# A change to a kernel

A Trainium2 kernel in raw Bass. Each change is traced through the code before it is run; then its result is given, and at the end why.

## The inputs

From the reference program:

~~~python
kernel_name = 'mk_seq_preln_d1_jaxref_r8_da3bb0'
~~~

The reference program's inputs, by name, type and shape:

~~~text
L0_attn_x: float32 [8, 512, 128]
L0_attn_Wq: float32 [128, 128]
L0_attn_bq: float32 [128]
L0_attn_Wk: float32 [128, 128]
L0_attn_bk: float32 [128]
L0_attn_Wv: float32 [128, 128]
L0_attn_bv: float32 [128]
L0_attn_Wo: float32 [128, 128]
L0_attn_bo: float32 [128]
L0_ffn_Wg_s: float32 [256, 128]
L0_ffn_Wu_s: float32 [256, 128]
L0_ffn_Wd_s: float32 [128, 256]
L0_ffn_Wg: float32 [8, 256, 128]
L0_ffn_Wu: float32 [8, 256, 128]
L0_ffn_Wd: float32 [8, 128, 256]
L0_ffn_Wr: float32 [8, 128]
L0_ffn_rb: float32 [8]
~~~

## The kernel

This version passes the check below. Parts that the changes do not touch are left out, as marked.

~~~python
from contextlib import ExitStack
import numpy as np
import concourse.bass as bass
from concourse import mybir
ALU = mybir.AluOpType
ACT = mybir.ActivationFunctionType
F32 = mybir.dt.float32
F16 = mybir.dt.float16
U32 = mybir.dt.uint32
P = 128
ROWS, SEQ, DM = 8, 512, 128
HEADS, DK = 16, 8
GROUPS, PER = 4, 4
TT = SEQ // P
EXP, HID, CH = 9, 256, 2
ROUTED = EXP - 1
PAD = ROUTED + 6
EPS = 1e-5
GRID = 256.0
MAGIC = 1.5 * 2.0 ** 31
KSCALE = 16.0
QSCALE = (GRID / KSCALE) * 30.0 / (np.sqrt(DK) * 2.0 * np.pi)
SIN_SCALE = -float(np.nextafter(np.float32(2.0 * np.pi / GRID), np.float32(0.0)))
XSCALE, WSCALE = 256.0, 64.0
UNSCALE = 1.0 / (XSCALE * WSCALE)
# ... lines 26 to 42 stand in the diff
SROUNDS = [u - VROUNDS[u] for u in range(HALVES + 1)]
def sine_attention_moe_kernel(nc, x, wq, bq, wk, bk, wv, bv, wo, bo, wgu, wd, wr, rb, ident, out):
    with ExitStack() as ctx:
        def sb(name, shape, dt=F32):
            return ctx.enter_context(nc.sbuf_tensor(name, shape, dt))
# ... lines 48 to 51 left out
        score = [ps(f"score{i}", [P, 2, SEQ]) for i in range(2)]
        o_ps = ps("o_ps", [P, SEQ])
        g_ps = ps("g_ps", [P, SEQ])
        u_ps = ps("u_ps", [P, SEQ])
        d_ps = ps("d_ps", [P, SEQ])
# ... lines 57 to 63 left out
        wgu_hi = sb("wgu_hi", [P, EXP * 2 * HID], F16)
        wgu_lo = sb("wgu_lo", [P, EXP * 2 * HID], F16)
        wd_s = sb("wd_s", [P, EXP, CH, DM])
        wq_s, wk_s, wv_s, wo_s, id_s = (sb(n, [P, DM]) for n in ("wq_s", "wk_s", "wv_s", "wo_s", "id_s"))
        bv_s, bo_s = sb("bv_s", [P, DM]), sb("bo_s", [P, DM])
        bq_s, bk_s, bqs, bks = (sb(n, [P, 1]) for n in ("bq_s", "bk_s", "bqs", "bks"))
        wr_s, rb_s = sb("wr_s", [P, ROUTED]), sb("rb_s", [P, ROUTED])
        stats = [sb(f"stats{i}", [P, TT, 6]) for i in range(2)]
        mv = [sb(f"mv{i}", [P, TT, 2]) for i in range(2)]
        var_eps = [sb(f"var_eps{i}", [P, TT]) for i in range(2)]
        rstd = [sb(f"rstd{i}", [P, TT]) for i in range(2)]
        xn = [sb(f"xn{i}", [P, TT, DM]) for i in range(2)]
        turn_v, turn_p = sb("turn_v", [P, 1]), sb("turn_p", [P, 1])
        minus_half = sb("minus_half", [P, TT])
        xn_t = sb("xn_t", [P, SEQ])
        qf, kf = sb("qf", [P, SEQ]), sb("kf", [P, SEQ])
# ... lines 80 to 86 stand in the diff
        acc = sb("acc", [P, TT, DM])
        logit, tanh_z = sb("logit", [P, TT, ROUTED]), sb("tanh_z", [P, TT, ROUTED])
        prob, rest = sb("prob", [P, TT, PAD]), sb("rest", [P, TT, PAD])
        top8, wanted = sb("top8", [P, TT, 8]), sb("wanted", [P, TT, 8])
        weight = sb("weight", [P, TT, ROUTED])
        q_dram = nc.dram_tensor("q_parts", (2 * P, SEQ), F16, kind="Internal").ap()
        k_dram = nc.dram_tensor("k_parts", (2 * P, SEQ), F16, kind="Internal").ap()
        ld_x0, ld_x, ld_id, ld_wqk, ld_wv, ld_small, ld_wo, ld_gu, ld_r = (
            sem(n) for n in ("ld_x0", "ld_x", "ld_id", "ld_wqk", "ld_wv", "ld_small", "ld_wo", "ld_gu", "ld_r"))
# ... lines 96 to 98 left out
        weights_split = sem("weights_split")
# ... lines 100 to 106 left out
        xt1_done, xt_ready = sem("xt1_done"), sem("xt_ready")
        q_done, k_done, v_done = sem("q_done"), sem("k_done"), sem("v_done")
        qf_ready, kf_ready, v_ready = sem("qf_ready"), sem("kf_ready"), sem("v_ready")
        q_hi_ready, k_hi_ready = sem("q_hi_ready"), sem("k_hi_ready")
        q_split, k_split = sem("q_split"), sem("k_split")
        q_stored, k_stored = sem("q_stored"), sem("k_stored")
# ... lines 113 to 118 left out
        o_ready, y_done, x1_done = sem("o_ready"), sem("y_done"), sem("x1_done")
        xt2_done, x2_ready, x2_hi_ready, x2_lo_ready = (sem(n) for n in ("xt2_done", "x2_ready", "x2_hi_ready", "x2_lo_ready"))
        r_done, logit_ready, tanh_ready = sem("r_done"), sem("logit_ready"), sem("tanh_ready")
        prob_ready, top_ready, wanted_ready, rest_ready, weight_ready = (
            sem(n) for n in ("prob_ready", "top_ready", "wanted_ready", "rest_ready", "weight_ready"))
        gate_done, up_done, gate_ready, hid_ready, down_done = (
            sem(n) for n in ("gate_done", "up_done", "gate_ready", "hid_ready", "down_done"))
        scaled_ready = sem("scaled_ready")
        acc_added = sem("acc_added")
        acc_free = sem("acc_free")
        def x_row(b):
            return x_all[:, bass.ds(b * (TT * DM), TT * DM)]
        def x_tile(b, t):
            return x_all[:, bass.ds(b * (TT * DM) + t * DM, DM)]
# ... lines 133 to 145 stand in the diff
            x_tiles = x.rearrange("b (t p) d -> p b t d", p=P)
            out_rows = out.rearrange("b (t p) d -> b p t d", p=P)
            sync.dma_start(x_row(0).rearrange("p (t d) -> p t d", t=TT), x_tiles[:, 0]).then_inc(ld_x0, 16)
            sync.dma_start(wq_s[:, :], wq).then_inc(ld_wqk, 16)
            sync.dma_start(wk_s[:, :], wk).then_inc(ld_wqk, 16)
            sync.dma_start(wv_s[:, :], wv).then_inc(ld_wv, 16)
            for b in range(1, ROWS):
                sync.dma_start(x_all[:, b * TT * DM:(b + 1) * TT * DM].rearrange("p (t d) -> p t d", t=TT),
                               x_tiles[:, b]).then_inc(ld_x, 16)
            sync.dma_start(wgu_f[:, :].rearrange("p (e c) -> p e c", e=EXP),
                           wgu.rearrange("e p c -> p e c")).then_inc(ld_gu, 16)
            sync.dma_start(wo_s[:, :], wo).then_inc(ld_wo, 16)
            sync.dma_start(wd_s[:, :, :, :], wd.rearrange("e (c p) n -> p e c n", p=P)).then_inc(acc_free, 16)
            def spread(split_count, stored_count, par, name, split, stored_, loaded, dram):
                sync.wait_ge(split, split_count)
# ... lines 161 to 165 left out
                for g in range(4):
                    if name == "q":
                        sync.dma_start(queries[par][32 * g:32 * g + 32, :, :], whole[g // 2]).then_inc(loaded, 16)
                    else:
                        for a in range(PER):
                            r = 32 * g + DK * a
                            sync.dma_start(keys[par][r:r + DK, a::PER, :], rows[g % 2, a]).then_inc(loaded, 16)
            def prepare(n, par, first):
                split_count, stored_count = held(sync, n + 1), held(sync, n * 32 + 32)
                spread(split_count, stored_count, par, "q", q_split, q_stored, q_loaded, q_dram)
                if first:
                    sync.wait_ge(zero_k, 1)
                spread(split_count, stored_count, par, "k", k_split, k_stored, k_loaded, k_dram)
            def store(j):
                row, count = held(sync, j), held(sync, j * ROUTED + ROUTED)
                sync.wait_ge(acc_added, count)
# ... lines 182 to 194 stand in the diff
                sync.wait_ge(q_stored, 32 * ROWS)
                sync.wait_ge(k_stored, 32 * ROWS)
            steps(sync, prologue, step, epilogue)
        @block.tensor
        def _(pe):
            def transposes(n, which, bank):
                pe.wait_ge(xn_ready[which], n + 1)
# ... lines 202 to 219 stand in the diff
                j, kt, pair = u // 2 // TT, u // 2 % TT, u % 2
                if u == 0:
                    pe.wait_ge(q_loaded, b * 64 + 64)
                    pe.wait_ge(k_loaded, b * 256 + 256)
                if not (first and u < 2):
                    pe.wait_ge(reduced, b * HALVES + u - 1)
                for i in range(2):
                    mm = pe.matmul(score[u % 2][:, i, :], keys[par][:, j * PER + 2 * pair + i, kt * P:(kt + 1) * P],
                                   queries[par][:, j, :], start=True, stop=True)
                mm.then_inc(scored, 1)
            def sum_values(b, par, k, first):
                j, kt = k // TT, k % TT
                pe.wait_ge(sined, b * HALVES + 2 * k + 2)
                if k == 0:
                    pe.wait_ge(v_ready, b + 1)
                    if not first:
                        pe.wait_ge(o_ready, b)
                for a in range(PER):
                    h = (j * PER + a) * 32
# ... lines 239 to 277 stand in the diff
                                   start=(c == 0 and t == 0), stop=(c == CH - 1 and t == TT - 1),
                                   skip_group_check=True)
# ... lines 280 to 332 stand in the diff
            act.dma_start(id_s[:, :], ident).then_inc(ld_id, 16)
            act.dma_start(bq_s[:, :], bq).then_inc(ld_small, 16)
            act.dma_start(bk_s[:, :], bk).then_inc(ld_small, 16)
            act.dma_start(bv_s[:, :], bv.partition_broadcast(P)).then_inc(ld_small, 16)
            act.dma_start(bo_s[:, :], bo.partition_broadcast(P)).then_inc(ld_small, 16)
            act.dma_start(rb_s[:, :], rb.partition_broadcast(P)).then_inc(ld_small, 16)
            act.dma_start(wr_s[:, :], wr).then_inc(ld_r, 16)
            def copy_xt(n, first):
# ... lines 341 to 357 stand in the diff
            def sine(b, u, first):
                k = u // 2
                act.wait_ge(reduced, b * HALVES + u + 1)
                if not (first and k < 2):
                    act.wait_ge(summed, b * UNITS + k - 1)
                act.activation(attn[k % 2][:, 2 * (u % 2):2 * (u % 2) + 2, :], phase[u % 4][:, :, :], ACT.Sin,
                               scale=SIN_SCALE).then_inc(sined, 1)
# ... lines 365 to 374 stand in the diff
            def silu(j, p):
                act.wait_ge(gate_done, j * PIECES + p + 1)
                if p >= 2:
                    act.wait_ge(hid_ready, j * PIECES + p - 1)
                act.activation(gate[p % 2][:, :], g_ps[:, :], ACT.Silu, scale=UNSCALE).then_inc(gate_ready, 1)
            def prologue():
                act.preload_act_table(ACT.Silu)
                act.wait_ge(ld_small, 80)
                act.activation(bqs[:, :], bq_s[:, :], ACT.Copy, scale=float(QSCALE)).then_inc(bias_ready, 1)
                act.activation(bks[:, :], bk_s[:, :], ACT.Copy, scale=KSCALE).then_inc(bias_ready, 1)
                act.wait_ge(bias_ready, 2)
# ... lines 386 to 423 stand in the diff
            def turn_after(signal, count):
                dve.wait_ge(signal, count)
                dve.memset(turn_v[:, :], 0.0)
            def norm_stats(n, which):
                for t in range(TT):
                    ins = dve.bn_stats(stats[which][:, t, :], x_tile(n, t))
                ins.then_inc(stats_done[which], 1)
                turn_after(stats_done[which], n + 1)
                for t in range(TT):
                    ins = dve.bn_aggr(mv[which][:, t, :], stats[which][:, t, :])
                ins.then_inc(mv_done[which], 1)
                dve.wait_ge(mv_done[which], n + 1)
                dve.tensor_scalar(var_eps[which][:, :], mv[which][:, :, 1], EPS, None, ALU.add).then_inc(var_ready[which], 1)
            def norm_apply(n, which, first):
                dve.wait_ge(rstd_ready[which], n + 1)
                if which == 0 and not first:
                    dve.wait_ge(xt1_done, n)
                for t in range(TT):
                    ins = dve.tensor_scalar(xn[which][:, t, :], x_tile(n, t), mv[which][:, t, 0:1],
                                            rstd[which][:, t:t + 1], ALU.subtract, ALU.mult)
                ins.then_inc(xn_ready[which], 1)
# ... lines 445 to 451 stand in the diff
                    ins = dve.tensor_tensor(dst, src, bias, ALU.add)
                ins.then_inc(v_ready, 1)
            def round_turns(b, u, first):
                dve.wait_ge(scored, b * HALVES + u + 1)
                if not (first and u < 4):
                    dve.wait_ge(sined, b * HALVES + u - 3)
                dve.tensor_scalar(phase[u % 4][:, :, :], score[u % 2][:, :, :], MAGIC, None, ALU.add).then_inc(rounded_v, 1)
            def reduce_turns(b, u):
                if round_on_vector(u):
                    dve.wait_ge(rounded_v, b * VROUNDS[HALVES] + VROUNDS[u] + 1)
                else:
                    dve.wait_ge(rounded_s, b * SROUNDS[HALVES] + SROUNDS[u] + 1)
                dve.scalar_tensor_tensor(out=phase[u % 4][:, :, :], in0=phase[u % 4][:, :, :], scalar=MAGIC,
                                         in1=score[u % 2][:, :, :], op0=ALU.subtract, op1=ALU.subtract).then_inc(reduced, 1)
            def residual(j):
                dve.wait_ge(y_done, j + 1)
# ... lines 468 to 480 stand in the diff
                dve.tensor_scalar(prob[:, :, 0:ROUTED], tanh_z[:, :, :], 0.5, 0.5, ALU.mult, ALU.add).then_inc(prob_ready, 1)
                turn_after(prob_ready, j + 1)
                for t in range(TT):
                    ins = dve.max(top8[:, t, :], prob[:, t, 0:ROUTED])
# ... lines 485 to 488 left out
                for t in range(TT):
# ... lines 490 to 492 left out
                dve.tensor_tensor(weight[:, :, :], prob[:, :, 0:ROUTED], rest[:, :, 0:ROUTED], ALU.subtract).then_inc(weight_ready, 1)
            def hidden(j, p):
                dve.wait_ge(up_done, j * PIECES + p + 1)
                dve.wait_ge(gate_ready, j * PIECES + p + 1)
                if p >= 2:
                    dve.wait_ge(down_done, j * PIECES + p - 1)
                dve.scalar_tensor_tensor(out=hid[p % 2][:, :], in0=u_ps[:, :], scalar=UNSCALE, in1=gate[p % 2][:, :],
                                         op0=ALU.mult, op1=ALU.mult).then_inc(hid_ready, 1)
            def weigh(j, e):
                dve.wait_ge(down_done, j * PIECES + CH * (e + 1))
                d = d_ps[:, :].rearrange("p (t n) -> p t n", t=TT)
                if e == 0:
                    dve.wait_ge(acc_free, j * 16 + 16)
                    dve.tensor_tensor(acc[:, :, :].rearrange("p t n -> p (t n)"), d_ps[:, :], x_row(j), ALU.add).then_inc(scaled_ready, 1)
                    return
                if e > 2:
                    dve.wait_ge(acc_added, j * ROUTED + e - 2)
                if e == 1:
# ... lines 511 to 522 stand in the diff
                norm_stats(0, 0)
                norm_apply(0, 0, True)
# ... lines 525 to 567 stand in the diff
            def inv_sqrt(n, which):
                pool.wait_ge(var_ready[which], n + 1)
                pool.tensor_tensor(rstd[which][:, :], var_eps[which][:, :], minus_half[:, :], ALU.pow).then_inc(rstd_ready[which], 1)
            def add_bo(n):
                pool.wait_ge(xn_ready[0], n + 1)
                row = x_row(n).rearrange("p (t d) -> p t d", t=TT)
                pool.tensor_tensor(row, row, bo_s[:, :].unsqueeze(1).broadcast_to([P, TT, DM]), ALU.add).then_inc(res_ready, 1)
            def split(n, name, full, ready, hi_ready, done, stored_, first):
                pool.wait_ge(ready, n + 1)
                if not first:
                    pool.wait_ge(stored_, n * 32)
                pool.tensor_tensor(turn_p[:, :], minus_half[:, 0:1], minus_half[:, 0:1], ALU.add)
# ... lines 580 to 596 stand in the diff
                pool.memset(prob[:, :, :], -1.0)
                pool.memset(vals[0][:, :, :], 0.0)
                pool.memset(vals[1][:, :, :], 0.0)
# ... lines 600 to 602 left out
                prepare(0, True)
                pool.wait_ge(ld_gu, 16)
                pool.tensor_scalar(wgu_f[:, :], wgu_f[:, :], WSCALE, 1.0, ALU.mult, ALU.mult).then_inc(split_step, 1)
                pool.wait_ge(split_step, 1)
# ... lines 607 to 626 stand in the diff
    import concourse.bacc as _bacc
    from concourse.bass_utils import run_bass_kernel_spmd as _run
    order = np.arange(DM).reshape(PER, GROUPS, DK).transpose(1, 0, 2).reshape(-1)
    gate = np.concatenate([np.asarray(L0_ffn_Wg_s)[None], np.asarray(L0_ffn_Wg)]).transpose(0, 2, 1)
    up = np.concatenate([np.asarray(L0_ffn_Wu_s)[None], np.asarray(L0_ffn_Wu)]).transpose(0, 2, 1)
    down = np.concatenate([np.asarray(L0_ffn_Wd_s)[None], np.asarray(L0_ffn_Wd)]).transpose(0, 2, 1)
# ... lines 633 to 648 left out
~~~

## The check

Each version is built for the chip and then run in the instruction-level simulator with its race detector on. The run must end, and the outputs must be finite and agree with the reference within bounds. A version can fail by a data race, a semaphore race, a deadlock, NaN or inf, wrong values, a read of memory that it has not written, or a refusal by the build. The simulator fills memory that was never written with NaN and refuses most reads of bytes that still belong to an earlier tile.

## Change 1, to the kernel above

~~~diff
--- before.py
+++ after.py
@@ -26,17 +26,25 @@
 HALVES = 2 * GROUPS * TT
 UNITS = HALVES // 2
 PIECES = EXP * CH
-S_COPYO, S_OUT, S_RES = 2, 3, 4
+LAG = 4
+S_COPYO, S_OUT, S_RES = 3, 3, 4
 S_APPLY2, S_XT2, S_COPYX2 = 6, 7, 8
-S_ROUTE, S_LOGIT, S_TANH, S_TOP = 9, 10, 11, 12
+S_ROUTE, S_LOGIT, S_TANH, S_TOP = 9, 10, 11, 13
 S_LN1, S_APPLY1 = 0, 2
-S_XT1, S_COPYX1, S_Q, S_COPYQ, S_K, S_COPYK, S_V, S_COPYV = 3, 4, 5, 6, 7, 8, 9, 10
-S_FFN = 11
+S_XT1, S_COPYX1, S_Q, S_COPYQ, S_K, S_COPYK, S_V, S_COPYV = 3, 4, 6, 7, 8, 9, 10, 11
+S_FFN, FIRST_PIECES = 13, 13
+LATE = {0: 13, 1: 14, 2: 15, 5: 16, 11: 17}
+LATE_SLOT = {p: s for s, p in LATE.items()}
 def piece_slot(p):
-    return S_FFN + (p * (HALVES - 2 - S_FFN)) // (PIECES - 1)
-PIECES_AT = [[p for p in range(PIECES) if piece_slot(p) == s] for s in range(HALVES)]
-DOWN_AT = [[p for p in range(PIECES) if (piece_slot(p + 1) if p + 1 < PIECES else HALVES - 1) == s]
-           for s in range(HALVES)]
+    if p < FIRST_PIECES:
+        return S_FFN + (p * (HALVES - 1 - S_FFN)) // (FIRST_PIECES - 1)
+    return HALVES + LATE_SLOT[p]
+def down_slot(p):
+    return piece_slot(p + 1) if p + 1 < PIECES else piece_slot(p) + 1
+def pieces_at(which, s):
+    return [(back, p) for back in (2, 1) for p in range(PIECES) if which(p) == s + HALVES * (back - 1)]
+PIECES_AT = [pieces_at(piece_slot, s) for s in range(HALVES)]
+DOWN_AT = [pieces_at(down_slot, s) for s in range(HALVES)]
 def round_on_vector(u):
     return u % 4 == 3
 VROUNDS = [sum(round_on_vector(x) for x in range(u)) for u in range(HALVES + 1)]
@@ -80,7 +88,8 @@
         parts = {n: sb(n, [P, SEQ], F16) for n in ("q_hi", "q_lo", "k_hi", "k_lo")}
         o_t = sb("o_t", [P, SEQ])
         x2_t = sb("x2_t", [P, SEQ])
-        x2_hi, x2_lo = sb("x2_hi", [P, SEQ], F16), sb("x2_lo", [P, SEQ], F16)
+        x2_hi = [sb(f"x2_hi{i}", [P, SEQ], F16) for i in range(2)]
+        x2_lo = [sb(f"x2_lo{i}", [P, SEQ], F16) for i in range(2)]
         gate = [sb(f"gate{i}", [P, SEQ]) for i in range(2)]
         hid = [sb(f"hid{i}", [P, SEQ]) for i in range(2)]
         scaled = [sb(f"scaled{i}", [P, TT, DM]) for i in range(2)]
@@ -133,13 +142,25 @@
         block = ctx.enter_context(nc.Block())
         def held(eng, value):
             return value if isinstance(value, int) else eng.snap(value)
+        class Has:
+            def __init__(self, b):
+                loop = not isinstance(b, int)
+                self.first = not loop and b == 0
+                self.attend = loop or b < ROWS
+                self.next = loop or b + 1 < ROWS
+                self.prev = loop or 1 <= b
+                self.prev2 = loop or 2 <= b
+            def back(self, n):
+                return self.prev if n == 1 else self.prev2
         def steps(eng, prologue, step, epilogue):
             prologue()
-            step(0, 0, True, False)
-            with eng.Fori(0, (ROWS - 2) // 2) as i:
-                step(i * 2 + 1, 1, False, False)
-                step(i * 2 + 2, 0, False, False)
-            step(ROWS - 1, 1, False, True)
+            step(0, 0, Has(0))
+            step(1, 1, Has(1))
+            with eng.Fori(0, (ROWS - 4) // 2) as i:
+                step(i * 2 + 2, 0, Has(i))
+                step(i * 2 + 3, 1, Has(i))
+            for b in range(ROWS - 2, ROWS + 1):
+                step(b, b % 2, Has(b))
             epilogue()
         @block.sync
         def _(sync):
@@ -182,13 +203,13 @@
                 sync.dma_start(out_rows[bass.ds(row, 1)].rearrange("a p t d -> p (a t) d"), acc[:, :, :]).then_inc(acc_free, 16)
             def prologue():
                 prepare(0, 0, True)
-            def step(b, par, first, last):
-                if not last:
-                    if first:
+            def step(b, par, has):
+                if has.next:
+                    if has.first:
                         sync.wait_ge(consts, 1)
-                    prepare(b + 1, 1 - par, first)
-                if not first:
-                    store(b - 1)
+                    prepare(b + 1, 1 - par, has.first)
+                if has.prev2:
+                    store(b - 2)
             def epilogue():
                 store(ROWS - 1)
                 sync.wait_ge(acc_free, 16 * ROWS + 16)
@@ -202,18 +223,26 @@
                 for t in range(TT):
                     mm = pe.transpose(bank[:, t * P:(t + 1) * P], xn[which][:, t, :], id_s[:, :])
                 return mm
-            def xt1(n):
-                transposes(n, 0, d_ps).then_inc(xt1_done, 1)
-            def project_q(n):
+            def xt1(n, prev2):
+                if prev2:
+                    pe.wait_ge(hid_ready, (n - 3) * PIECES + LATE[2] + 1)
+                transposes(n, 0, u_ps).then_inc(xt1_done, 1)
+            def project_q(n, has):
                 pe.wait_ge(xt_ready, n + 1)
-                pe.matmul(d_ps[:, :], wq_s[:, :], xn_t[:, :], start=True, stop=True).then_inc(q_done, 1)
+                if has and has.prev2:
+                    pe.wait_ge(gate_ready, (n - 3) * PIECES + LATE[5] + 1)
+                elif has and has.prev:
+                    pe.wait_ge(x1_done, n - 1)
+                elif has:
+                    pe.wait_ge(v_ready, n)
+                pe.matmul(g_ps[:, :], wq_s[:, :], xn_t[:, :], start=True, stop=True).then_inc(q_done, 1)
             def project_k(n):
                 pe.wait_ge(qf_ready, n + 1)
-                pe.matmul(d_ps[:, :], wk_s[:, :], xn_t[:, :], start=True, stop=True).then_inc(k_done, 1)
+                pe.matmul(g_ps[:, :], wk_s[:, :], xn_t[:, :], start=True, stop=True).then_inc(k_done, 1)
             def project_v(n):
                 pe.wait_ge(kf_ready, n + 1)
                 for t in range(TT):
-                    mm = pe.matmul(d_ps[:, t * P:(t + 1) * P], xn_t[:, t * P:(t + 1) * P], wv_s[:, :],
+                    mm = pe.matmul(g_ps[:, t * P:(t + 1) * P], xn_t[:, t * P:(t + 1) * P], wv_s[:, :],
                                    start=True, stop=True)
                 mm.then_inc(v_done, 1)
             def scores(b, par, u, first):
@@ -239,39 +268,51 @@
                     mm = pe.matmul(o_ps[32 * a:32 * a + 32, :], vals[par][:, kt, h:h + 32], attn[k % 2][:, a, :],
                                    start=(k == 0), stop=(k == UNITS - 1))
                 mm.then_inc(summed, 1)
-            def project_out(j):
+            def project_out(j, prev2):
                 pe.wait_ge(o_ready, j + 1)
+                if prev2:
+                    pe.wait_ge(gate_ready, (j - 1) * PIECES + LATE[2] + 1)
+                else:
+                    pe.wait_ge(v_ready, j + 2)
                 for t in range(TT):
                     mm = pe.matmul(g_ps[:, t * P:(t + 1) * P], o_t[:, t * P:(t + 1) * P], wo_s[:, :],
                                    start=True, stop=True)
                 mm.then_inc(y_done, 1)
-            def xt2(j):
+            def xt2(j, prev2):
+                if prev2:
+                    pe.wait_ge(hid_ready, (j - 1) * PIECES + LATE[5] + 1)
                 transposes(j, 1, u_ps).then_inc(xt2_done, 1)
             def route(j):
                 pe.wait_ge(x2_ready, j + 1)
-                pe.wait_ge(x1_done, j + 1)
-                for t in range(TT):
-                    mm = pe.matmul(g_ps[:, t * ROUTED:(t + 1) * ROUTED], x2_t[:, t * P:(t + 1) * P], wr_s[:, :],
+                pe.wait_ge(x2_hi_ready, j + 1)
+                for t in range(TT):
+                    mm = pe.matmul(u_ps[:, t * ROUTED:(t + 1) * ROUTED], x2_t[:, t * P:(t + 1) * P], wr_s[:, :],
                                    start=True, stop=True)
                 mm.then_inc(r_done, 1)
-            def gate_up(j, p):
+            def gate_up(b, par, back, p, has):
+                j, x = b - back, (par + back) % 2
                 e, c = p // CH, p % CH
                 if p == 0:
                     pe.wait_ge(x2_lo_ready, j + 1)
-                    pe.wait_ge(logit_ready, j + 1)
+                if p == LATE[5]:
+                    pe.wait_ge(x1_done, b)
+                    if has.next:
+                        pe.wait_ge(xt_ready, b + 2)
+                if p == LATE[11] or (p == 0 and not has.prev2):
+                    pe.wait_ge(logit_ready, b)
+                    if has.next:
+                        pe.wait_ge(v_ready, b + 2)
                 for bank, off, free, done in ((g_ps, 0, gate_ready, gate_done), (u_ps, HID, hid_ready, up_done)):
-                    if p:
+                    if p or has.prev2:
                         pe.wait_ge(free, j * PIECES + p)
                     w = e * 2 * HID + off + c * P
-                    pe.matmul(bank[:, :], wgu_hi[:, w:w + P], x2_hi[:, :], start=True, stop=False)
-                    pe.matmul(bank[:, :], wgu_hi[:, w:w + P], x2_lo[:, :], start=False, stop=False)
-                    pe.matmul(bank[:, :], wgu_lo[:, w:w + P], x2_hi[:, :], start=False, stop=True).then_inc(done, 1)
-            def down(j, p, prepared):
+                    pe.matmul(bank[:, :], wgu_hi[:, w:w + P], x2_hi[x][:, :], start=True, stop=False)
+                    pe.matmul(bank[:, :], wgu_hi[:, w:w + P], x2_lo[x][:, :], start=False, stop=False)
+                    pe.matmul(bank[:, :], wgu_lo[:, w:w + P], x2_hi[x][:, :], start=False, stop=True).then_inc(done, 1)
+            def down(j, p, has):
                 e, c = p // CH, p % CH
                 pe.wait_ge(hid_ready, j * PIECES + p + 1)
-                if p == 0 and prepared:
-                    pe.wait_ge(v_ready, j + 3)
-                if c == 0 and e:
+                if c == 0 and (e or has.prev2):
                     pe.wait_ge(scaled_ready, j * EXP + e)
                 for t in range(TT):
                     mm = pe.matmul(d_ps[:, t * P:(t + 1) * P], hid[p % 2][:, t * P:(t + 1) * P], wd_s[:, e, c, :],
@@ -280,53 +321,56 @@
                 mm.then_inc(down_done, 1)
             def prologue():
                 pe.wait_ge(ld_id, 16)
-                xt1(0)
+                xt1(0, False)
                 pe.wait_ge(ld_wqk, 32)
-                project_q(0)
+                project_q(0, None)
                 project_k(0)
                 pe.wait_ge(ld_wv, 16)
                 project_v(0)
-            def experts_slot(j, s, prepared):
-                for p in PIECES_AT[s]:
-                    gate_up(j, p)
-                for p in DOWN_AT[s]:
-                    down(j, p, prepared)
-            def step(b, par, first, last):
+            def experts(b, par, s, has):
+                for back, p in PIECES_AT[s]:
+                    if has.back(back):
+                        gate_up(b, par, back, p, has)
+            def downs(b, s, has):
+                for back, p in DOWN_AT[s]:
+                    if has.back(back):
+                        down(b - back, p, has)
+            def step(b, par, has):
+                if isinstance(b, int) and b == 1:
+                    for q in (ld_wo, acc_free, ld_r):
+                        pe.wait_ge(q, 16)
+                    pe.wait_ge(weights_split, 1)
                 for s in range(HALVES):
-                    scores(b, par, s, first)
-                    if s == 1 and not first:
-                        sum_values(b - 1, 1 - par, UNITS - 1, False)
-                    elif s % 2 and s > 1:
-                        sum_values(b, par, (s - 3) // 2, first)
-                    if s == S_OUT and not first:
-                        project_out(b - 1)
-                    if s == S_XT2 and not first:
-                        xt2(b - 1)
-                    if s == S_ROUTE and not first:
-                        route(b - 1)
-                    if not last:
+                    if has.attend:
+                        scores(b, par, s, has.first)
+                    experts(b, par, s, has)
+                    if s % 2 == 0 and s >= LAG and has.attend:
+                        sum_values(b, par, (s - LAG) // 2, has.first)
+                    if s % 2 == 0 and s < LAG and has.prev:
+                        sum_values(b - 1, 1 - par, UNITS + (s - LAG) // 2, False)
+                    downs(b, s, has)
+                    if has.prev:
+                        if s == S_OUT:
+                            project_out(b - 1, has.prev2)
+                        if s == S_XT2:
+                            xt2(b - 1, has.prev2)
+                        if s == S_ROUTE:
+                            route(b - 1)
+                    if has.next:
                         if s == S_XT1:
-                            xt1(b + 1)
+                            xt1(b + 1, has.prev2)
                         if s == S_Q:
-                            project_q(b + 1)
+                            project_q(b + 1, has)
                         if s == S_K:
                             project_k(b + 1)
                         if s == S_V:
                             project_v(b + 1)
-                    if not first:
-                        experts_slot(b - 1, s, not last)
-                if first:
-                    for q in (ld_wo, acc_free, ld_r):
-                        pe.wait_ge(q, 16)
-                    pe.wait_ge(weights_split, 1)
             def epilogue():
-                j = ROWS - 1
-                sum_values(j, 1, UNITS - 1, False)
-                project_out(j)
-                xt2(j)
-                route(j)
-                for s in range(S_FFN, HALVES):
-                    experts_slot(j, s, False)
+                b, has = ROWS + 1, Has(ROWS + 1)
+                has.prev = False
+                for s in range(S_FFN):
+                    experts(b, b % 2, s, has)
+                    downs(b, s, has)
             steps(pe, prologue, step, epilogue)
         @block.scalar
         def _(act):
@@ -341,17 +385,17 @@
                 act.wait_ge(xt1_done, n + 1)
                 if not first:
                     act.wait_ge(v_done, n)
-                act.activation(xn_t[:, :], d_ps[:, :], ACT.Copy).then_inc(xt_ready, 1)
+                act.activation(xn_t[:, :], u_ps[:, :], ACT.Copy).then_inc(xt_ready, 1)
             def scale_q(n, first):
                 act.wait_ge(q_done, n + 1)
                 if not first:
                     act.wait_ge(q_split, n)
-                act.activation(qf[:, :], d_ps[:, :], ACT.Identity, bias=bqs[:, 0:1], scale=float(QSCALE)).then_inc(qf_ready, 1)
+                act.activation(qf[:, :], g_ps[:, :], ACT.Identity, bias=bqs[:, 0:1], scale=float(QSCALE)).then_inc(qf_ready, 1)
             def scale_k(n, first):
                 act.wait_ge(k_done, n + 1)
                 if not first:
                     act.wait_ge(k_split, n)
-                act.activation(kf[:, :], d_ps[:, :], ACT.Identity, bias=bks[:, 0:1], scale=KSCALE).then_inc(kf_ready, 1)
+                act.activation(kf[:, :], g_ps[:, :], ACT.Identity, bias=bks[:, 0:1], scale=KSCALE).then_inc(kf_ready, 1)
             def round_turns(b, u):
                 act.wait_ge(scored, b * HALVES + u + 1)
                 act.activation(phase[u % 4][:, :, :], score[u % 2][:, :, :], ACT.Copy, bias=MAGIC).then_inc(rounded_s, 1)
@@ -365,10 +409,10 @@
             def copy_o(j):
                 act.wait_ge(summed, j * UNITS + UNITS)
                 act.activation(o_t[:, :], o_ps[:, :], ACT.Copy).then_inc(o_ready, 1)
-            def copy_x2(j):
+            def copy_x2(j, x):
                 act.wait_ge(xt2_done, j + 1)
                 act.activation(x2_t[:, :], u_ps[:, :], ACT.Copy, scale=XSCALE).then_inc(x2_ready, 1)
-                act.activation(x2_hi[:, :], u_ps[:, :], ACT.Copy, scale=XSCALE).then_inc(x2_hi_ready, 1)
+                act.activation(x2_hi[x][:, :], u_ps[:, :], ACT.Copy, scale=XSCALE).then_inc(x2_hi_ready, 1)
             def tanh_half(j):
                 act.wait_ge(logit_ready, j + 1)
                 act.activation(tanh_z[:, :, :], logit[:, :, :], ACT.Tanh, scale=0.5).then_inc(tanh_ready, 1)
@@ -386,38 +430,38 @@
                 copy_xt(0, True)
                 scale_q(0, True)
                 scale_k(0, True)
-            def step(b, par, first, last):
+            def silus(b, s, has):
+                for back, p in PIECES_AT[s]:
+                    if has.back(back):
+                        silu(b - back, p)
+            def step(b, par, has):
                 for s in range(HALVES):
-                    if not round_on_vector(s):
+                    if has.attend and not round_on_vector(s):
                         round_turns(b, s)
-                    if s:
-                        sine(b, s - 1, first)
-                    elif not first:
+                    if s and has.attend:
+                        sine(b, s - 1, has.first)
+                    elif s == 0 and has.prev:
                         sine(b - 1, HALVES - 1, False)
-                    if s == S_COPYO and not first:
-                        copy_o(b - 1)
-                    if s == S_COPYX2 and not first:
-                        copy_x2(b - 1)
-                    if s == S_TANH and not first:
-                        tanh_half(b - 1)
-                    if not last:
+                    silus(b, s, has)
+                    if has.prev:
+                        if s == S_COPYO:
+                            copy_o(b - 1)
+                        if s == S_COPYX2:
+                            copy_x2(b - 1, 1 - par)
+                        if s == S_TANH:
+                            tanh_half(b - 1)
+                    if has.next:
                         if s == S_COPYX1:
                             copy_xt(b + 1, False)
                         if s == S_COPYQ:
                             scale_q(b + 1, False)
                         if s == S_COPYK:
                             scale_k(b + 1, False)
-                    if not first:
-                        for p in PIECES_AT[s]:
-                            silu(b - 1, p)
             def epilogue():
-                j = ROWS - 1
-                sine(j, HALVES - 1, False)
-                copy_o(j)
-                copy_x2(j)
-                tanh_half(j)
-                for p in range(PIECES):
-                    silu(j, p)
+                b, has = ROWS + 1, Has(ROWS + 1)
+                has.prev = False
+                for s in range(S_FFN):
+                    silus(b, s, has)
             steps(act, prologue, step, epilogue)
         @block.vector
         def _(dve):
@@ -445,7 +489,7 @@
             def place_v(n, par):
                 dve.wait_ge(v_done, n + 1)
                 for t in range(TT):
-                    src = d_ps[:, t * P:(t + 1) * P].rearrange("p (a j d) -> p a j d", a=PER, j=GROUPS)
+                    src = g_ps[:, t * P:(t + 1) * P].rearrange("p (a j d) -> p a j d", a=PER, j=GROUPS)
                     bias = bv_s[:, :].rearrange("p (a j d) -> p a j d", a=PER, j=GROUPS)
                     base = vals[par][:, t, :]
                     dst = bass.AP(base.tensor, base.offset, [base.ap[0], [32, PER], [PER * 32 + DK, GROUPS], [1, DK]])
@@ -468,13 +512,13 @@
                 dve.wait_ge(res_ready, j + 1)
                 dve.tensor_tensor(x_row(j), g_ps[:, :], x_row(j), ALU.add).then_inc(x1_done, 1)
                 turn_after(x1_done, j + 1)
-            def split_x2(j):
+            def split_x2(j, x):
                 dve.wait_ge(x2_hi_ready, j + 1)
-                dve.tensor_tensor(x2_lo[:, :], x2_t[:, :], x2_hi[:, :], ALU.subtract).then_inc(x2_lo_ready, 1)
+                dve.tensor_tensor(x2_lo[x][:, :], x2_t[:, :], x2_hi[x][:, :], ALU.subtract).then_inc(x2_lo_ready, 1)
             def logits(j):
                 dve.wait_ge(r_done, j + 1)
                 bias = rb_s[:, :].unsqueeze(1).broadcast_to([P, TT, ROUTED])
-                dve.scalar_tensor_tensor(out=logit[:, :, :], in0=g_ps[:, 0:TT * ROUTED].rearrange("p (t e) -> p t e", t=TT),
+                dve.scalar_tensor_tensor(out=logit[:, :, :], in0=u_ps[:, 0:TT * ROUTED].rearrange("p (t e) -> p t e", t=TT),
                                          scalar=1.0 / XSCALE, in1=bias, op0=ALU.mult, op1=ALU.add).then_inc(logit_ready, 1)
             def top_two(j):
                 dve.wait_ge(tanh_ready, j + 1)
@@ -511,12 +555,13 @@
                     dve.wait_ge(weight_ready, j + 1)
                 w = weight[:, :, e - 1:e].broadcast_to([P, TT, DM])
                 dve.tensor_tensor(scaled[e % 2][:, :, :], d, w, ALU.mult).then_inc(scaled_ready, 1)
-            def experts_slot(j, s):
-                for p in PIECES_AT[s]:
-                    hidden(j, p)
-                for p in DOWN_AT[s]:
-                    if p % CH == CH - 1:
-                        weigh(j, p // CH)
+            def hiddens(b, s, has):
+                for back, p in PIECES_AT[s]:
+                    if has.back(back):
+                        hidden(b - back, p)
+                for back, p in DOWN_AT[s]:
+                    if has.back(back) and p % CH == CH - 1:
+                        weigh(b - back, p // CH)
             def prologue():
                 dve.memset(keys[0][:, :, :].rearrange("p h t -> p (h t)").bitcast(U32), 0).then_inc(zero_k, 1)
                 dve.wait_ge(ld_x0, 16)
@@ -525,43 +570,39 @@
                 dve.wait_ge(ld_small, 80)
                 dve.wait_ge(consts, 1)
                 place_v(0, 0)
-            def step(b, par, first, last):
-                if first:
+            def step(b, par, has):
+                if has.first:
                     dve.wait_ge(ld_x, 16 * (ROWS - 1))
                 for s in range(HALVES):
-                    if round_on_vector(s):
-                        round_turns(b, s, first)
-                    reduce_turns(b, s)
-                    if s == S_RES and not first:
-                        residual(b - 1)
-                        norm_stats(b - 1, 1)
-                    if s == S_APPLY2 and not first:
-                        norm_apply(b - 1, 1, False)
-                    if s == S_COPYX2 and not first:
-                        split_x2(b - 1)
-                    if s == S_LOGIT and not first:
-                        logits(b - 1)
-                    if s == S_TOP and not first:
-                        top_two(b - 1)
-                    if not last:
+                    if has.attend:
+                        if round_on_vector(s):
+                            round_turns(b, s, has.first)
+                        reduce_turns(b, s)
+                    hiddens(b, s, has)
+                    if has.prev:
+                        if s == S_RES:
+                            residual(b - 1)
+                            norm_stats(b - 1, 1)
+                        if s == S_APPLY2:
+                            norm_apply(b - 1, 1, False)
+                        if s == S_COPYX2:
+                            split_x2(b - 1, 1 - par)
+                        if s == S_LOGIT:
+                            logits(b - 1)
+                        if s == S_TOP:
+                            top_two(b - 1)
+                    if has.next:
                         if s == S_LN1:
                             norm_stats(b + 1, 0)
                         if s == S_APPLY1:
                             norm_apply(b + 1, 0, False)
                         if s == S_COPYV:
                             place_v(b + 1, 1 - par)
-                    if not first:
-                        experts_slot(b - 1, s)
             def epilogue():
-                j = ROWS - 1
-                residual(j)
-                norm_stats(j, 1)
-                norm_apply(j, 1, False)
-                split_x2(j)
-                logits(j)
-                top_two(j)
-                for s in range(S_FFN, HALVES):
-                    experts_slot(j, s)
+                b, has = ROWS + 1, Has(ROWS + 1)
+                has.prev = False
+                for s in range(S_FFN):
+                    hiddens(b, s, has)
             steps(dve, prologue, step, epilogue)
         @block.gpsimd
         def _(pool):
@@ -580,17 +621,24 @@
                 pool.tensor_copy(parts[f"{name}_hi"][:, :], full[:, :]).then_inc(hi_ready, 1)
                 pool.wait_ge(hi_ready, n + 1)
                 pool.tensor_tensor(parts[f"{name}_lo"][:, :], full[:, :], parts[f"{name}_hi"][:, :], ALU.subtract).then_inc(done, 1)
+            def split_q(n, first):
+                split(n, "q", qf, qf_ready, q_hi_ready, q_split, q_stored, first)
+            def split_k(n, first):
+                split(n, "k", kf, kf_ready, k_hi_ready, k_split, k_stored, first)
             def prepare(n, first):
                 inv_sqrt(n, 0)
-                split(n, "q", qf, qf_ready, q_hi_ready, q_split, q_stored, first)
-                split(n, "k", kf, kf_ready, k_hi_ready, k_split, k_stored, first)
+                split_q(n, first)
+                split_k(n, first)
                 add_bo(n)
-            def add_experts(j):
-                for r in range(ROUTED):
-                    pool.wait_ge(scaled_ready, j * EXP + r + 2)
-                    if r:
-                        pool.wait_ge(acc_added, j * ROUTED + r)
-                    pool.tensor_tensor(acc[:, :, :], acc[:, :, :], scaled[(r + 1) % 2][:, :, :], ALU.add).then_inc(acc_added, 1)
+            def add_experts(b, s, has):
+                for back, p in DOWN_AT[s]:
+                    e, j = p // CH, b - back
+                    if not has.back(back) or p % CH != CH - 1 or e == 0:
+                        continue
+                    pool.wait_ge(scaled_ready, j * EXP + e + 1)
+                    if e > 1:
+                        pool.wait_ge(acc_added, j * ROUTED + e - 1)
+                    pool.tensor_tensor(acc[:, :, :], acc[:, :, :], scaled[e % 2][:, :, :], ALU.add).then_inc(acc_added, 1)
             def prologue():
                 pool.memset(minus_half[:, :], -0.5)
                 pool.memset(wanted[:, :, :], -1.0)
@@ -607,20 +655,24 @@
                 pool.tensor_copy(wgu_hi[:, :], wgu_f[:, :]).then_inc(split_step, 1)
                 pool.wait_ge(split_step, 2)
                 pool.tensor_tensor(wgu_lo[:, :], wgu_f[:, :], wgu_hi[:, :], ALU.subtract).then_inc(weights_split, 1)
-            def step(b, par, first, last):
-                if not last:
-                    inv_sqrt(b + 1, 0)
-                if not first:
-                    inv_sqrt(b - 1, 1)
-                if not last:
-                    split(b + 1, "q", qf, qf_ready, q_hi_ready, q_split, q_stored, False)
-                    split(b + 1, "k", kf, kf_ready, k_hi_ready, k_split, k_stored, False)
-                    add_bo(b + 1)
-                if not first:
-                    add_experts(b - 1)
+            def step(b, par, has):
+                for s in range(HALVES):
+                    add_experts(b, s, has)
+                    if has.prev and s == S_RES:
+                        inv_sqrt(b - 1, 1)
+                    if has.next:
+                        if s == S_LN1:
+                            inv_sqrt(b + 1, 0)
+                        if s == S_COPYQ:
+                            split_q(b + 1, False)
+                        if s == S_COPYK:
+                            split_k(b + 1, False)
+                            add_bo(b + 1)
             def epilogue():
-                inv_sqrt(ROWS - 1, 1)
-                add_experts(ROWS - 1)
+                b, has = ROWS + 1, Has(ROWS + 1)
+                has.prev = False
+                for s in range(S_FFN):
+                    add_experts(b, s, has)
             steps(pool, prologue, step, epilogue)
 def kernel(L0_attn_x, L0_attn_Wq, L0_attn_bq, L0_attn_Wk, L0_attn_bk, L0_attn_Wv, L0_attn_bv, L0_attn_Wo, L0_attn_bo,
            L0_ffn_Wg_s, L0_ffn_Wu_s, L0_ffn_Wd_s, L0_ffn_Wg, L0_ffn_Wu, L0_ffn_Wd, L0_ffn_Wr, L0_ffn_rb):
~~~

### Trace

1. Hunks in order.
   - Constants: `S_COPYO` 2 to 3, `S_TOP` 13, new projection slots, `S_FFN` 13, `LATE`, `piece_slot`, `down_slot`, `pieces_at`.
   - Buffers: `x2_hi` and `x2_lo` become pairs.
   - `Has` and `steps`: steps 0 to 8, with a two-trip loop, plus an epilogue.
   - Sync: `store(b - 2)`.
   - PE: xt1 moves from `d_ps` to `u_ps`; q/k/v move to `g_ps`; route moves to `u_ps`; new waits in `project_out`, `xt2`, `gate_up`, `down`; new slot order.
   - ACT: bank names, `silus`, and `silus` placed before the copies.
   - DVE: bank names, `hiddens` placed before the residual, norm, logit and `place_v` blocks.
   - Pool: `prepare` is split over slots; `add_experts` goes by slot.

2. Tables. HALVES = 32, UNITS = 16, PIECES = 18. For p < 13, `piece_slot` = 13 + 18p//12, giving 13, 14, 16, 17, 19, 20, 22, 23, 25, 26, 28, 29, 31. Pieces 13, 14, 15, 16, 17 get 32, 33, 34, 37, 43. So `PIECES_AT` holds (2,13), (2,14), (2,15), (2,16), (2,17) at slots 0, 1, 2, 5, 11. The downs of 12 to 17 fall at 0, 1, 2, 5, 11, 12 of the second step. All 18 pieces appear once.

3. Row coverage. Steps 0 and 1 are static, the loop trips give b = 2, 3 and 4, 5, then 6, 7, 8 follow. `Has(8)` has no attend and no next. The epilogue uses b = 9 with `prev` False and `prev2` True, slots 0 to 12: the late pieces of row 7. Stores are 0 to 6 in steps 2 to 8 and row 7 in the epilogue, so `acc_free` ends at 16 + 8·16 = 144, equal to `16 * ROWS + 16`. Every row is covered.

4. Start-up on `u_ps` and `g_ps`. Is the old reader gone before each write? Step 0: xt1(1) follows project_q(0), which waited `xt_ready` 1. project_q(1) waits `v_ready` 1, so place_v(0) has read `g_ps`. Step 1: project_out(0) waits `v_ready` 2, from place_v(1) in step 0. xt1(2) follows project_q(1)'s wait on `xt_ready` 2. project_q(2) waits `x1_done` 1, the residual of row 0, at slot 4. gate_up(0,0) at slot 13 waits `logit_ready` 1 and `v_ready` 3, both raised on DVE at slots 10 and 11. These waits precede the bank writes, and the start-up is ordered.

5. Lag of `sum_values`. At slot s, k = (s-4)/2 needs `sined` b·32 + s - 2, so sine of u = s-3, issued by ACT at slot s-2. At slots 0 and 2 the prior row's k = 14 and 15 are summed. copy_o at ACT slot 3 waits `summed` for 16 units, met at PE slot 2. sine(b,2) at ACT slot 3 waits `summed` b·16, also met there. project_out at PE slot 3 waits `o_ready`, and copy_o needs nothing later from PE. No cycle.

6. Accumulator chain. down with c == 0 waits `scaled_ready` j·9 + e, so `d_ps` has been read. For e = 0 this is all nine weighs of the previous row; weigh(j-1,8) is at slot 12 and down(j,0) at slot 14. weigh(j,0) at slot 16 waits `acc_free` j·16+16, the store of row j-1, which waits `acc_added` from Pool's adds at slot 12. Sync reaches it after prepare(b+1), fed at slots 7 and 9. `scaled[e % 2]` matches between weigh and add. The wait on the store also covers the previous row's readers of `scaled`.

7. `x2_hi`/`x2_lo` pairs. copy_x2(b-1, 1-par) writes index 1-par. gate_up uses (par+back)%2: back 1 gives 1-par, the same buffer; back 2 gives par, the row b-2 buffer. copy_x2 at slot 8 of step b therefore leaves alone what piece 17 of row b-2 reads at slot 11. Closed by the index.

8. Steady step, early slots, b = 2. Slot 0: gate_up(0,13) waits `gate_ready` 13 and `hid_ready` 13. Slot 3: project_out(1) waits `gate_ready` 16, and xt1(3) waits `hid_ready` 16; both are satisfied by piece 15's silu and hidden at slot 2. Slot 5: gate_up(0,16) waits `x1_done` 2 and `xt_ready` 4. Does DVE reach the residual before it blocks on hidden(0,16)? residual(1) is in DVE slot 4 and hidden(0,16) in slot 5; copy_xt(3) is in ACT slot 4 and silu(0,16) in slot 5. The producers come first.

9. Slots 6 to 10, b = 2. project_q(3) waits `gate_ready` 17; xt2(1) waits `hid_ready` 17; project_k waits `qf_ready` 4; route(1) waits `x2_ready` 2 and `x2_hi_ready` 2; project_v waits `kf_ready` 4. logits(1) is at DVE slot 10. All producers stand at slots no later than DVE 10 or ACT 9.

10. Slot 11, b = 2. PE calls `experts`, so gate_up(0,17). `p == LATE[11]` holds, since LATE[11] = 17. It waits `logit_ready` 2, met by slot 10, and then `if has.next: pe.wait_ge(v_ready, b + 2)`, that is `v_ready` >= 4. `v_ready` rises only by `ins.then_inc(v_ready, 1)` in place_v: place_v(0) in the prologue, place_v(1) in step 0 and place_v(2) in step 1 make 3. The fourth comes from place_v(3) in step 2, with `S_COPYV` = 11.

11. Is place_v(3) reached on DVE? Slot 11 runs round_turns(11), reduce_turns(11), then `hiddens(b, s, has)`, and only afterwards `if s == S_COPYV: place_v(b + 1, 1 - par)`. `hiddens` finds (2,17) in `PIECES_AT[11]` with `has.back(2)` true, so hidden(0,17) does `dve.wait_ge(up_done, j * PIECES + p + 1)`, `up_done` >= 18. Earlier pieces 0 to 16 give 17. The eighteenth is the increment on the last up matmul of gate_up(0,17), which stands behind the `v_ready` >= 4 wait on PE. PE waits for DVE's place_v(3); DVE waits for PE's gate_up(0,17) before it. The cycle is closed.

12. Can anything break it? The wait and place_v are each in one in-order engine program; the Trainium skill describes each engine as having its own instruction stream, synchronized only through semaphores. project_v(3) at slot 10 has run, but its reader has not. No other block increments `v_ready` or `up_done`. ACT's silu(0,17) also waits on `gate_done` 18. The cycle does not depend on timing, and each slot 11 of a step with `has.prev2` and `has.next` has this form; step 2 meets it first.

13. top_two at slot 13 overwrites `weight` after weigh(b-2,8) at slot 12, behind its own wait on `prob_ready`, which a later DVE instruction raises, and weigh(j,1) at slot 19 waits `weight_ready`. `hid[0]` is rewritten by hidden(j,0) only after up_done(j,0), behind down(j-1,16) in PE order; the Trainium skill says matmuls complete in program order. No earlier race shows in steps 0 to 2.

14. Weighing: the bank and buffer hand-offs traced are ordered, while slot 11 of step 2 holds a certain two-engine cycle through `v_ready` and `up_done`. The forecast is a hang in the first loop trip, before any row is stored.

Verdict before the run: it deadlocks (chance of passing: 3 in 100).

### Result

The version deadlocked.

~~~text
DeadlockException: Deadlock detected!
simulate(): machine quiescent with 5 timeline(s) still parked — deadlock:
  Core 0: PE waits for DVE, DVE waits for PE.
  The program has branches, so an instruction said to be still to come may never run.
  Core 0: PE is stuck at I-1113 (EventSemaphore, just before kernel.py:309): v_ready (Sem132) is 3 and must be >= 4. DVE I-5521 (TensorTensor, kernel.py:496) would add 1, but comes 5 instructions after I-5515, where DVE is stuck; 2 more instructions would add to it.
  Core 0: DVE is stuck at I-5515 (EventSemaphore, just before kernel.py:543): up_done (Sem163) is 17 and must be >= 18. PE I-917 (Matmult, kernel.py:311) adds 1 on each pass of its loop, and PE is stuck in that loop at I-1113; 94 more instructions would add to it.
  Core 0: ACT is stuck at I-3867 (EventSemaphore, just before kernel.py:423): gate_done (Sem162) is 17 and must be >= 18. PE I-913 (Matmult, kernel.py:311) adds 1 on each pass of its loop, and PE is stuck in that loop at I-1113; 94 more instructions would add to it.
  Core 0: PL is stuck at I-6981 (RegisterAlu, just before kernel.py:641): scaled_ready (Sem167) is 8 and must be >= 9. DVE I-5376 (TensorTensor, kernel.py:557) adds 1 on each pass of its loop, and DVE is stuck in that loop at I-5515; 47 more instructions would add to it.
  Core 0: SP is stuck at I-7228 (FusedRegOps, just before kernel.py:203): acc_added (Sem168) is 7 and must be >= 8. PL I-6941 (TensorTensor, kernel.py:641) adds 1 on each pass of its loop, and PL is stuck in that loop at I-6981; 42 more instructions would add to it.
~~~

## Trying a fix

Steps 10 and 11 found this: PE holds at `v_ready` 3 of 4 in `gate_up`, DVE at `up_done` 17 of 18 in `hidden`. `S_COPYV` = 11 is at fault. `place_v` must precede slot 11's `hiddens`; slot 10 supplies that and keeps the needed bank wait.

~~~diff
--- before.py
+++ after.py
@@ -32,5 +32,5 @@
 S_ROUTE, S_LOGIT, S_TANH, S_TOP = 9, 10, 11, 13
 S_LN1, S_APPLY1 = 0, 2
-S_XT1, S_COPYX1, S_Q, S_COPYQ, S_K, S_COPYK, S_V, S_COPYV = 3, 4, 6, 7, 8, 9, 10, 11
+S_XT1, S_COPYX1, S_Q, S_COPYQ, S_K, S_COPYK, S_V, S_COPYV = 3, 4, 6, 7, 8, 9, 10, 10
 S_FFN, FIRST_PIECES = 13, 13
 LATE = {0: 13, 1: 14, 2: 15, 5: 16, 11: 17}
~~~

`place_v` now stands in DVE slot 10, after `logits`. It needs `v_done` from PE slot 10, which needs `kf_ready` from ACT slot 9, and nothing before that needs a later DVE instruction. `v_ready` therefore reaches 4 before `hidden(0,17)` blocks. The old readers of `vals` finish at PE slot 2. No count or buffer changes. The remaining risk is a race or late-step fault that the hang hid; the printed hand-offs look ordered, so a pass is likely. Chance of passing: 88 in 100.

The patched version deadlocked.

~~~text
DeadlockException: Deadlock detected!
simulate(): machine quiescent with 5 timeline(s) still parked — deadlock:
  The program has branches, so an instruction said to be still to come may never run.
  Core 0: PE is stuck at I-3313 (EventSemaphore, just before kernel.py:309): x1_done (Sem149) is 8 and must be >= 9. Everything found on this core that adds to it has run; DVE I-6690 (TensorTensor, kernel.py:513) is the last in program order.
  Core 0: SP is stuck at I-289 (DMACopy, kernel.py:203): acc_added (Sem168) is 62 and must be >= 64. PL I-7205 (TensorTensor, kernel.py:641) would add 1, but comes 1 instruction after I-7204, where PL is stuck; 1 more instruction would add to it.
[cut]
~~~

### A second try, on top of the first

The first fault is gone; a second one that it hid now shows, in the tail. PE waits in `gate_up` for `x1_done` >= 9 and holds 8. The PE epilogue passes b = 9, and piece 16 of row 7 runs `pe.wait_ge(x1_done, b)`. DVE calls `residual` once per row, for rows 0 to 7, so 8 is the final count. `acc_added` is 62 = 7 * 8 + 6, which fits piece 16 still missing. The new wait assumes a row b - 1 in every step, but the epilogue sets `has.prev = False`. Piece 17 has the same slip: `pe.wait_ge(logit_ready, b)` asks for 9 and `logits` gives 8. Both waits guard against that row's use of the banks, so each must hold only under `has.prev`. The message is cut after two timelines.

~~~diff
--- before.py
+++ after.py
@@ -296,9 +296,11 @@
                     pe.wait_ge(x2_lo_ready, j + 1)
                 if p == LATE[5]:
-                    pe.wait_ge(x1_done, b)
+                    if has.prev:
+                        pe.wait_ge(x1_done, b)
                     if has.next:
                         pe.wait_ge(xt_ready, b + 2)
                 if p == LATE[11] or (p == 0 and not has.prev2):
-                    pe.wait_ge(logit_ready, b)
+                    if has.prev:
+                        pe.wait_ge(logit_ready, b)
                     if has.next:
                         pe.wait_ge(v_ready, b + 2)
~~~

In the epilogue neither wait is emitted, and no projection, route or transpose touches `g_ps` or `u_ps` there; the `gate_ready` and `hid_ready` waits still order pieces 16 and 17. In steps 1 to 8 `has.prev` is true, so nothing changes. Slots 0 to 12 cover the last downs, `acc_added` reaches 64 and `acc_free` reaches 144. Only the tail's last pieces remain unrun, though wrong values would show only at the end; a pass is likely. Chance of passing: 90 in 100.

The patched version passed the check.

The run confirms that both hangs are gone together, and that no race or wrong value follows in the simulator; the patched version was not run on a chip. The patch cures the fault. It gives up one slot of room between `project_v` and `place_v` on DVE, and no piece is moved. The `logit_ready` guard was not tested alone, but an ungated wait for 9 could not be met. The check asks for no other mend.

## Why change 1 failed

A wait cannot be met when an increment that it still needs stands behind a wait that depends on it; the rule comes from code order and the message. Before the change `place_v` stood ahead of `experts_slot` in DVE's step, and the bank wait sat in `down`, behind the matmuls that `hidden` needs.

The second rule: a wait whose count is taken from the step can be met only if the increments of the whole program reach that count. The old epilogue ran `residual` and `logits` for row 7 and numbered its waits on them by that row.

A chip would hang too: the Trainium skill's architecture page gives each engine its own instruction stream, synchronized only by semaphores.

The trace in hindsight. Steps 10 and 11 decided it and hold, and step 12 named ACT's wait as the message shows it. Step 3 checked that the late pieces of row 7 are scheduled in the epilogue but did not evaluate their waits at b = 9. The first try's run met that second hang at `x1_done`; the forecast of that try allowed for a late fault without naming it. The patched version's run bears out the race reasoning of step 13 for the later steps too, in the simulator.

To carry over. When work is moved into a pipeline slot shared by several engines, compare each new wait with the producing engine's order inside that slot, and evaluate row-numbered waits again at the epilogue's index against the total number of increments.
